# A change to a kernel

A Trainium2 kernel in raw Bass. Each change is traced through the code before it is run; then its result is given, and at the end why.

## The inputs

From the reference program:

~~~python
kernel_name = 'mk_conv_attn_hybrid_d2_conv_nhwc512_r4_dab20a'
~~~

The reference program's inputs, by name, type and shape:

~~~text
x: float32 [32, 16, 32, 128]
L0_conv_coalition: int32 [16]
L0_conv_masks: int32 [5, 16, 16]
L0_conv_agent_temporal_mask: int32 [32, 32]
L0_conv_emb_W: float32 [16, 128]
L0_conv_Wq: float32 [128, 128]
L0_conv_bq: float32 [128]
L0_conv_Wk: float32 [128, 128]
L0_conv_bk: float32 [128]
L0_conv_Wv: float32 [128, 128]
L0_conv_bv: float32 [128]
L0_conv_Wo: float32 [128, 128]
L0_conv_bo: float32 [128]
L1_attn_Wq: float32 [128, 128]
L1_attn_bq: float32 [128]
L1_attn_Wk: float32 [128, 128]
L1_attn_bk: float32 [128]
L1_attn_Wv: float32 [128, 128]
L1_attn_bv: float32 [128]
L1_ffn_router_w: float32 [128, 8]
L1_ffn_router_b: float32 [8]
L1_ffn_gate_up_proj: float32 [8, 128, 512]
L1_ffn_gate_up_proj_bias: float32 [8, 512]
L1_ffn_down_proj: float32 [8, 256, 128]
L1_ffn_down_proj_bias: float32 [8, 128]
~~~

## The kernel

This version passes the check below. Parts that the changes do not touch are left out, as marked.

~~~python
from contextlib import ExitStack
import numpy as np
import concourse.bass as bass
from concourse import mybir
F32, F16, BF16, I32 = mybir.dt.float32, mybir.dt.float16, mybir.dt.bfloat16, mybir.dt.int32
ALU = mybir.AluOpType
ACT = mybir.ActivationFunctionType
AX = mybir.AxisListType
P = 128
B, A, T, C = 32, 16, 32, 128
H, HD = 8, 16
S = 5
TILES = A * T // P
TOK = A * T
PAIRS = B // 2
# ... lines 16 to 22 stand in the diff
REGION = B * TOK + BLOCK
BLOCKS = 2 * B * TOK // BLOCK + E
TURN = 8
TURNS = BLOCKS // TURN
NOW = TURN + 2
ROW = C + 4
LN_STEPS, ROUTE_STEPS, PLACE_STEPS = 7, 22, 15
NO_SLOT = 1e6
HALF = 64
CONST = {}
def _constants():
    parts, at = {0: [], 1: []}, [0, 0]
    def put(late, name, a):
        full = np.zeros((P, a.shape[1]), np.float32)
        full[: a.shape[0]] = a
        CONST[name] = (at[late], a.shape[1])
        at[late] += a.shape[1]
        parts[late].append(full)
    r = np.arange(P)
# ... lines 42 to 47 stand in the diff
    put(1, "before", (r[:, None] < r[None, :]) * 1.0)
    put(1, "rank_of", np.tile(float(E) - np.arange(E), (P, 8)))
    put(1, "region", np.tile(np.arange(E) * float(REGION), (P, 8)))
    put(1, "block_no", np.tile(np.arange(BLOCKS) * 1.0, (P, 1)))
    tok = np.arange(B)[None, :, None] * TOK + r[:, None, None] * TILES + np.arange(TILES)[None, None, :]
    put(1, "slot1", (2.0 * tok + 1).reshape(P, -1))
    return np.concatenate(parts[0], 1), np.concatenate(parts[1], 1)
EARLY, LATE = _constants()
class Named(dict):
    def __getattr__(self, name):
        return self[name]
def const(cst, name):
    at, n = CONST[name]
    return cst[:, at:at + n]
def need(eng, sem, count):
    if isinstance(count, int) and count <= 0:
        return
    eng.wait_ge(sem, count)
def most(count, top):
    return min(count, top) if isinstance(count, int) else count
def pipelined(eng, steps, depth, unroll, work):
    def body(m, n):
        for together in work:
            running = []
            for stage, f, *args in together if isinstance(together, list) else [together]:
                if not isinstance(m, int) or 0 <= m - stage < steps:
                    running.append(f(m - stage, (n - stage) % unroll, *args) or iter(()))
            while running:
                for one in running[:2]:
                    if next(one, "end") == "end":
                        running.remove(one)
    for m in range(depth):
        body(m, m)
    with eng.Fori(0, (steps - depth) // unroll) as turn:
        for n in range(depth, depth + unroll):
            body(unroll * turn + n, n)
    for m in range(steps, steps + depth - 1):
        body(m, m)
def agent_attention(nc, cst, resid, ones16, x, coalition, masks, emb_W, Wq, bq, Wk, bk, Wv, bv, Wo, bo, consts):
    with ExitStack() as ctx:
        def sb(name, shape, dt=F32):
            return ctx.enter_context(nc.sbuf_tensor(name, shape, dt))
# ... lines 90 to 157 stand in the diff
        @block.sync
        def _(sp):
            sp.dma_start(cst[:], consts).then_inc(s.consts_in, 16)
# ... lines 161 to 167 stand in the diff
            for g, loaded in enumerate(r_in):
                part = slice(GROUP * g, GROUP * (g + 1))
                sp.dma_start(resid[:, part, :], x_tok[part].rearrange("b p c -> p b c")).then_inc(loaded, 16)
            def second_pass(m):
                for u in range(2):
                    need(sp, s.xT_psum, 2 * m + u - 1)
                    sp.dma_start(xb[:, u, :], x_tok[2 * m + u]).then_inc(x_in[u], 16)
            second_pass(0)
            with sp.Fori(1, PAIRS) as m:
                second_pass(m)
        @block.gpsimd
        def _(pool):
            g = nc.gpsimd
            g.memset(half[:], -0.5).then_inc(s.half_set, 1)
            pool.wait_ge(s.coal_in, 16)
            g.indirect_dma_start(emb16[:], None, emb_W, bass.IndirectOffsetOnAxis(ap=coal[:], axis=0)).then_inc(s.emb_in, 16)
# ... lines 184 to 308 stand in the diff
            t = nc.tensor
            def first(g):
                pe.wait_ge(r_in[g], 16)
                for b in range(GROUP * g, GROUP * (g + 1)):
                    need(pe, s.gst_done, b - 3)
                    for j in range(TILES):
                        last = t.transpose(ps[:, b % 4, j * P:(j + 1) * P], resid[:, b, j * P:(j + 1) * P], ident)
                    last.then_inc(s.gT_psum, 1)
            pe.wait_ge(s.consts_in, 16)
            first(0)
            pe.wait_ge(s.setup_v, 4)
            t.matmul(ps[:, 4, 0:S * A], mrep[:], ident[0:S * A, 0:S * A], start=True, stop=True).then_inc(s.setup_pe, 1)
# ... lines 321 to 327 stand in the diff
            pe.wait_ge(s.gst_done, B)
            for q in range(A):
                last = t.transpose(ps[0:HALF, q // 4, (q % 4) * P:(q % 4 + 1) * P], msum[:, q, :], ident)
            last.then_inc(s.setup_pe, 1)
            pe.wait_ge(s.gsum_done, 1)
            t.matmul(ps[:, 7, 0:2 * B], group, gsum[:].rearrange("p n b -> p (n b)"), start=True, stop=True).then_inc(s.gmean_psum, 1)
            pe.wait_ge(s.spread_done, 1)
            def xT(k, ring, u):
                b = 2 * k + u
                need(pe, x_in[u], 16 * k + 16)
# ... lines 338 to 441 stand in the diff
        def _(dve):
            v = nc.vector
            steps = [0]
            def step(ins):
                ins.then_inc(s.setup_v, 1)
                steps[0] += 1
                dve.wait_ge(s.setup_v, steps[0])
            dve.wait_ge(s.consts_in, 16)
            dve.wait_ge(s.masks_in, 16)
            step(v.memset(ones16[:], 1.0))
            step(v.tensor_scalar(mflt[:], mraw[:], 0.0, None, ALU.is_gt))
# ... lines 453 to 468 stand in the diff
            step(v.tensor_tensor(brow[:], ps[0:1, 6, 0:C], bo_row[:], ALU.add))
            step(v.tensor_scalar(brow[:], brow[:], WS, None, ALU.mult))
            row = brow[:].rearrange("p (o c) -> p o c", o=1).to_broadcast([1, TILES, C])
            hi, lo = (bo_hl[r:r + 1, :].rearrange("p (o c) -> p o c", o=TILES) for r in (0, 32))
            step(v.tensor_copy(hi, row))
            step(v.tensor_copy(lo, row))
            step(v.tensor_tensor(brow[:], brow[:], bo_hl[0:1, 0:C], ALU.subtract))
            step(v.tensor_copy(lo, row))
            for b in range(B):
                dve.wait_ge(s.gT_psum, b + 1)
                v.bn_stats(gst6[:, b, :], ps[:, b % 4, :]).then_inc(s.gst_done, 1)
            dve.wait_ge(s.gst_done, B)
            even, dev_even, odd, dev_odd = (gst6[:, :, n] for n in (1, 2, 4, 5))
            step(v.tensor_tensor(gtmp[:, 0, :], even, even, ALU.mult))
            step(v.tensor_tensor(gtmp[:, 1, :], odd, odd, ALU.mult))
            step(v.tensor_tensor(gtmp[:, 1, :], gtmp[:, 0, :], gtmp[:, 1, :], ALU.add))
            step(v.tensor_tensor(gtmp[:, 0, :], dev_even, dev_odd, ALU.add))
            step(v.scalar_tensor_tensor(gsum[:, 1, :], gtmp[:, 0, :], 2.0 / TOK, gtmp[:, 1, :], ALU.mult, ALU.add))
# ... lines 487 to 495 stand in the diff
            v.tensor_copy(gmean[:].rearrange("p n b -> p (n b)"), ps[:, 7, 0:2 * B]).then_inc(s.gst_done, 1)
            dve.wait_ge(s.gst_done, B + 1)
            step(v.tensor_tensor(gtmp[:, 0, :], gmean[:, 0, :], gmean[:, 0, :], ALU.mult))
            v.scalar_tensor_tensor(gtmp[:, 1, :], gmean[:, 1, :], GN_EPS, gtmp[:, 0, :], ALU.add, ALU.subtract).then_inc(s.gvar_done, 1)
            dve.wait_ge(s.rstd_done, 1)
            step(v.scalar_tensor_tensor(nmr[:], gmean[:, 0, :], -1.0, rstd[:], ALU.mult, ALU.mult))
            step(v.tensor_tensor(shift[:], embT[:].rearrange("p (o a) -> p o a", o=1).to_broadcast([P, B, A]),
                                 nmr[:].rearrange("p (b o) -> p b o", o=1).to_broadcast([P, B, A]), ALU.add))
# ... lines 504 to 542 stand in the diff
                v.reciprocal(recip[:].rearrange("p n g -> p (n g)"), bank_d).then_inc(s.recip_done, 1)
            def add(k, ring, u):
# ... lines 545 to 556 stand in the diff
    def step(ins, wait=True):
        ins.then_inc(sem, 1)
        done[0] += 1
        if wait:
            eng.wait_ge(sem, base + done[0])
    return step
def woven_chain(eng, sem, base):
    done = [0]
    def step(ins, wait=True):
        ins.then_inc(sem, 1)
        done[0] += 1
        count = base + done[0]
        yield
        if wait:
            eng.wait_ge(sem, count)
    return step
def token_mixer(nc, cst, resid, ones16, ident, late, ffn, rows_dram, Wq, bq, Wk, bk, Wv, bv, router_w, router_b,
# ... lines 574 to 576 left out
    with ExitStack() as ctx:
        def sb(name, shape, dt=F32):
            return ctx.enter_context(nc.sbuf_tensor(name, shape, dt))
# ... lines 580 to 592 left out
        half = sb("m_half", [P, 8])
# ... lines 594 to 616 left out
        ps = ctx.enter_context(nc.psum_tensor("m_ps", [P, 8, TOK], F32))
        bank_x, bank_q, banks_kv, bank_s, banks_o, bank_r = ps[:, 0], ps[:, 1], ps[:, 2:4], ps[:, 4], ps[:, 5:7], ps[:, 7]
# ... lines 619 to 626 left out
        def _(sp):
            sp.dma_start(cst[:], late).then_inc(s.late_in, 16)
            sp.dma_start(wq[:], Wq).then_inc(s.small_in, 16)
            sp.dma_start(wkv[:, 0, :], Wk).then_inc(s.small_in, 16)
            sp.dma_start(wkv[:, 1, :], Wv).then_inc(s.small_in, 16)
            sp.dma_start(wr[:], router_w).then_inc(s.small_in, 16)
            sp.dma_start(bq_col[:], bq.rearrange("(c o) -> c o", o=1)).then_inc(s.small_in, 16)
            sp.dma_start(bkv_f[:, 0, :], bk.rearrange("(o c) -> o c", o=1)).then_inc(s.small_in, 16)
            sp.dma_start(bkv_f[:, 1, :], bv.rearrange("(o c) -> o c", o=1)).then_inc(s.small_in, 16)
            sp.dma_start(rb[:], router_b.rearrange("(o e) -> o e", o=1).to_broadcast([P, E])).then_inc(s.small_in, 16)
            sp.dma_start(w1_f[:], gate_up.rearrange("e c i -> c e i")).then_inc(s.w1_in, 16)
            sp.dma_start(w2_f[:], down.rearrange("e (n i) c -> i e n c", n=2)).then_inc(s.w2_in, 16)
            sp.dma_start(b1_f[:], gate_up_bias.rearrange("(o e) i -> o (e i)", o=1)).then_inc(s.b_in, 16)
            sp.dma_start(b2_f[:], down_bias.rearrange("(o e) c -> o (e c)", o=1)).then_inc(s.b_in, 16)
            sp.wait_ge(s.set_v, 10)
            sp.dma_start(rows_dram[E * REGION:E * REGION + BLOCK].rearrange("(n p) w -> p n w", p=P), ffn["nobody"][:]).then_inc(s.nobody_in, 16)
            sp.wait_ge(s.table, 2)
            for e in range(E):
                row = sp.value_load(ffn["tail_i"][0:1, e:e + 1], min_val=e * REGION, max_val=(e + 1) * REGION - BLOCK)
                sp.dma_start(rows_dram[bass.ds(row, BLOCK)].rearrange("(n p) w -> p n w", p=P), ffn["nobody"][:]).then_inc(s.nobody_in, 16)
            sp.wait_ge(s.nobody_in, 16 * (E + 1))
        @block.gpsimd
        def _(pool):
            g = nc.gpsimd
            g.memset(half[:], -0.5).then_inc(s.set_g, 1)
# ... lines 652 to 654 left out
            def biases_low(k, ring):
# ... lines 656 to 658 left out
                g.tensor_tensor(b1_f[:], b1_f[:], b1_row[0:1, :], ALU.subtract).then_inc(s.bl_done, 1)
                g.tensor_tensor(b2_f[:], b2_f[:], b2_row[0:1, :], ALU.subtract).then_inc(s.bl_done, 1)
# ... lines 661 to 668 left out
            def send(k, ring, u):
                slot = 2 * ring + u
# ... lines 671 to 680 left out
        def _(act):
            a = nc.scalar
            act.wait_ge(s.small_in, 16 * 8)
            def weights(k, ring):
# ... lines 685 to 716 left out
            def q(k, ring, u):
                b = 2 * k + u
                need(act, s.q_psum, b + 1)
                need(act, s.qf_done, b)
                a.activation(ef[:, 0, :], bank_q, ACT.Exp, bias=bq_col[:]).then_inc(s.qe_done, 1)
                a.activation(rf[:, 0, :], bank_q, ACT.Relu, bias=bq_col[:]).then_inc(s.qe_done, 1)
# ... lines 723 to 736 left out
            def hi(k, ring, u):
                d, slot = 2 * k + u, 2 * ring + u
                need(act, s.norm2, d + 1)
                need(act, s.rows_out, 16 * 16 * (k - 1))
                dst = rows[:, slot].bitcast(F16)[:, :, 0:C]
# ... lines 742 to 750 left out
        def _(pe):
            t = nc.tensor
            pe.wait_ge(s.set_v, 13)
            def xT(k, ring, u):
# ... lines 755 to 759 left out
                for j in range(TILES):
                    last = t.transpose(bank_x[:, j * P:(j + 1) * P], xn[:, u, j * P:(j + 1) * P], ident)
                last.then_inc(s.xT, 1)
            def q(k, ring, u):
                b = 2 * k + u
                need(pe, s.xt_done, b + 1)
                need(pe, s.qe_done, 2 * b)
                t.matmul(bank_q, wq[:], xt[:, u, :], start=True, stop=True).then_inc(s.q_psum, 1)
            def k_v(k, ring, u):
# ... lines 769 to 771 left out
                for n in range(2):
                    t.matmul(banks_kv[:, n], ones16[0:64, :], bkv_hl[:].rearrange("p i c -> p (i c)"), start=True, stop=False)
                    for i in range(2):
                        j = 2 * n + i
                        last = t.matmul(banks_kv[:, n, i * 2 * C:(i + 1) * 2 * C], xt[:, u, j * P:(j + 1) * P],
                                        wkv[:].rearrange("p w c -> p (w c)"), start=False, stop=i == 1)
                last.then_inc(s.kv_psum, 1)
            def sums(k, ring, u):
# ... lines 780 to 783 left out
                for j in range(TILES):
                    last = t.matmul(bank_s[:, 0:C + 2], kf[:, u, j * P:(j + 1) * P], vo[:, u, j, :], start=j == 0, stop=j == TILES - 1)
                last.then_inc(s.s_psum, 1)
            def outs(k, ring, u):
# ... lines 788 to 791 left out
                for j in range(TILES):
                    last = t.matmul(banks_o[:, j // 2, (j % 2) * 256:(j % 2) * 256 + C + H], qf[:, u, j * P:(j + 1) * P], kv[:, u, :],
                                    start=True, stop=True)
                last.then_inc(s.o_psum, 1)
            def xT2(k, ring, u):
# ... lines 797 to 799 left out
                for j in range(TILES):
                    last = t.transpose(bank_r[:, j * P:(j + 1) * P], xn2[:, u, j * P:(j + 1) * P], ident)
                last.then_inc(s.xT2, 1)
            def logits(k, ring, u):
# ... lines 804 to 806 left out
                for j in range(TILES):
                    n = (u * TILES + j) * E
                    last = t.matmul(bank_x[:, n:n + E], xt2[:, u, j * P:(j + 1) * P], wr[:], start=True, stop=True)
# ... lines 810 to 823 left out
        def _(dve):
# ... lines 825 to 837 left out
            step(v.tensor_copy(before16[:], const(cst, "before")))
# ... lines 839 to 851 left out
            def stats(k, ring, n, sem):
# ... lines 853 to 857 left out
                for u in range(2):
                    for j in range(TILES):
                        ins = v.bn_stats(st6[:, n, u * TILES + j, :], resid[:, b + u, j * C:(j + 1) * C])
# ... lines 861 to 871 left out
            def norm(k, ring, u, n, dst, pow_done, done):
# ... lines 873 to 879 left out
                for j in range(TILES):
                    i = u * TILES + j
                    ins = v.tensor_scalar(dst[:, u, j * C:(j + 1) * C], resid[:, b, j * C:(j + 1) * C],
# ... lines 883 to 912 left out
            def lo(k, ring, u):
                d, slot = 2 * k + u, 2 * ring + u
# ... lines 915 to 918 left out
            def route(k, ring):
                step = woven_chain(dve, s.route, ROUTE_STEPS * k)
                need(dve, s.lg_psum, 2 * k + 2)
                shape = [P, 8, E]
                wide = lambda ap: ap.rearrange("p (n o) -> p n o", o=1).to_broadcast(shape)
                rank3 = rank_of.rearrange("p (n e) -> p n e", e=E)
                bias = rb[:].rearrange("p (o e) -> p o e", o=1).to_broadcast(shape)
# ... lines 926 to 939 left out
            def placed(k, ring):
                d, slot = 2 * k, 2 * ring
# ... lines 942 to 1021 left out
def experts(nc, ident, ffn, rows_dram, res_dram):
    w1_hl, b1_hl, w2_hl, b2_hl = ffn["w1_hl"], ffn["b1_hl"], ffn["w2_hl"], ffn["b2_hl"]
    with ExitStack() as ctx:
        def sb(name, shape, dt=F32):
            return ctx.enter_context(nc.sbuf_tensor(name, shape, dt))
        ident16 = sb("e_ident16", [P, P], F16)
        ones16 = sb("e_ones16", [P, BLOCK], F16)
# ... lines 1029 to 1039 left out
        ps = ctx.enter_context(nc.psum_tensor("e_ps", [P, 8, 2 * BLOCK], F32))
# ... lines 1041 to 1171 left out
            def low(k, i, j):
                need(dve, s.hh_done, k + 1)
                need(dve, s.y_psum, k - 1)
                v.tensor_tensor(hid_hl[:, i % 2, 1].rearrange("p q c -> p (q c)"), hid[:, i % 2],
                                hid_hl[:, i % 2, 0].rearrange("p q c -> p (q c)"), ALU.subtract).then_inc(s.hl_done, 1)
# ... lines 1177 to 1212 left out
def build(nc, t):
    rows_dram = nc.dram_tensor("rows", (E * REGION + BLOCK, ROW), F32, kind="Internal").ap()
    res_dram = nc.dram_tensor("results", (2 * B * TOK, C), F32, kind="Internal").ap()
    with ExitStack() as ctx:
        def sb(name, shape, dt=F32):
            return ctx.enter_context(nc.sbuf_tensor(name, shape, dt))
        early = sb("early", [P, EARLY.shape[1]])
        resid = sb("resid", [P, B, TOK])
        ones16 = sb("ones16", [P, P], F16)
# ... lines 1222 to 1233 left out
        ident = const(early, "ident")
# ... lines 1235 to 1253 left out
~~~

## The check

Each version is built for the chip and then run in the instruction-level simulator with its race detector on. The run must end, and the outputs must be finite and agree with the reference within bounds. A version can fail by a data race, a semaphore race, a deadlock, NaN or inf, wrong values, a read of memory that it has not written, or a refusal by the build. The simulator fills memory that was never written with NaN and refuses most reads of bytes that still belong to an earlier tile.

## Change 1, to the kernel above

~~~diff
--- before.py
+++ after.py
@@ -16,7 +16,6 @@
 GROUP = 4
 WS = 64.0
 GN_EPS, LN_EPS, ATT_EPS = 1e-5, 1e-5, 1e-6
-ON_DVE = 7
 TABLE_STEP = 18
 E, I = 8, 256
 BLOCK = 256
@@ -42,6 +41,8 @@
     put(0, "ident", np.eye(P))
     put(0, "block8", r[:, None] // HD == np.arange(H)[None, :])
     put(0, "group", (r[:, None] // 4 == r[None, :] // 4) / 8.0)
+    put(0, "parity", (r[:, None] // HD) % 2 == np.arange(2)[None, :])
+    put(0, "pair_of", r[:, None] // (2 * HD) == np.arange(4)[None, :])
     put(0, "eye_qk", np.tile(np.eye(A), (S, 1)))
     put(1, "block_kv", (r[:, None] // HD == r[None, :] // HD) / float(TOK))
     put(1, "block_ks", (r[:, None] // HD == np.arange(H)[None, :]) / float(TOK))
@@ -90,68 +91,54 @@
         def sem(name):
             return ctx.enter_context(nc.semaphore(name))
         x_tok = x.rearrange("b a (tl j) c -> b (a tl) (j c)", j=TILES)
-        arena = sb("arena", [P, 2 * 2 * 2 * TOK * H], F16)
-        carved = [0]
-        def carve(shape, dt=F32):
-            n = int(np.prod(shape[1:])) * 2
-            at = carved[0]
-            carved[0] += n
-            ap = arena[0:shape[0], at:at + n].bitcast(dt)
-            if len(shape) == 3:
-                ap = ap.rearrange("p (m n) -> p m n", m=shape[1])
-            return ap
         ident, group, block8 = const(cst, "ident"), const(cst, "group"), const(cst, "block8")
-        wstage = carve([P, 4, C])
-        w_f = carve([P, 4, C])
-        w_hl = sb("w_hl", [P, 2, 4, C], F16)
+        parity, pair_of = const(cst, "parity"), const(cst, "pair_of")
+        w_f = sb("w_f", [P, 4, C])
         bias0 = sb("bias0", [P, 4])
+        bq_par = sb("bq_par", [P, 2])
+        bk_pair = sb("bk_pair", [P, 4])
         bo_row = sb("bo_row", [1, C])
         brow = sb("brow", [1, C])
         bo_hl = sb("bo_hl", [64, TOK], F16)
+        inv16 = sb("inv16", [64, P], F16)
         emb16 = sb("emb16", [A, C])
         embT = sb("embT", [P, A])
         coal = sb("coal", [A, 1], I32)
         shift = sb("shift", [P, B, A])
-        gst6 = carve([P, B, 6])
-        gsum = carve([P, 2, B])
-        gmean = carve([P, 2, B])
-        gtmp = carve([P, 2, B])
-        half = carve([P, B])
+        gst6 = sb("gst6", [P, B, 6])
+        gsum = sb("gsum", [P, 2, B])
+        gmean = sb("gmean", [P, 2, B])
+        gtmp = sb("gtmp", [P, 2, B])
+        half = sb("half", [P, B])
         rstd = sb("rstd", [P, B])
-        nmr = carve([P, B])
-        mraw = carve([S * A, A], I32)
-        mflt = carve([S * A, A])
-        mrep = carve([S * A, H, A])
-        mkq = carve([P, S, A])
+        nmr = sb("nmr", [P, B])
+        mraw = sb("mraw", [S * A, A], I32)
+        mflt = sb("mflt", [S * A, A])
+        mrep = sb("mrep", [S * A, H, A])
+        mkq = sb("mkq", [P, S, A])
         msum = sb("msum", [P, A, HALF])
-        mspread = sb("mspread", [P, A // 2, P], BF16)
-        bd = arena[:].rearrange("p (n u l g h q) -> p n u l g h q", n=2, u=2, l=2, h=H, q=A)
-        bdq, bdp = bd[:, 0], bd[:, 1]
+        mspread = sb("mspread", [P, A // 2, P])
         xb = sb("xb", [P, 2, TOK])
         xi = sb("xi", [P, 2, TOK])
-        xhl = sb("xhl", [P, 2, 2, TOK], F16)
-        t32 = sb("t32", [P, 4, TOK])
-        qhl = sb("qhl", [P, 2, 2, TOK], F16)
-        khl = sb("khl", [P, 2, 2, TOK], F16)
-        vhl = sb("vhl", [P, 6, 2, TOK], F16)
+        qm = sb("qm", [P, 2, T, 2, A])
+        km = sb("km", [P, 2, T, 4, A])
+        v32 = sb("v32", [P, 6, TOK])
+        vm = sb("vm", [P, 2, TILES * H, 4, HD])
         sm = sb("sm", [P, 2, TOK])
         rmax = sb("rmax", [P, 2, T])
         pt = sb("pt", [P, 2, TOK])
-        phl = sb("phl", [P, 2, 2, TOK], F16)
+        pm = sb("pm", [P, 2, TILES * H, 2, A])
         recip = sb("recip", [P, A // 2, 2 * TILES * H])
-        rparts = sb("rparts", [P, 3, A // 2, 2 * TILES * H], BF16)
         o32 = sb("o32", [P, 2, TOK])
-        othl = sb("othl", [P, 2, 2, TOK], F16)
+        ot32 = sb("ot32", [P, 2, TOK])
         ps = ctx.enter_context(nc.psum_tensor("ps", [P, 8, TOK], F32))
         bank_xy, bank_q, bank_k, bank_vo, bank_s, bank_t, bank_d = (ps[:, n, :] for n in range(7))
         s = Named({n: sem(n) for n in """
             consts_in weights_in masks_in coal_in emb_in r0_in r1_in r2_in r3_in r4_in r5_in r6_in r7_in x0_in x1_in
             setup_v spread_done half_set setup_pe gT_psum gst_done gvar_done gsum_done gmean_psum rstd_done
-            xT_psum xi_done xh_done xl_done q_psum k_psum v_psum q32_done qh_done ql_done k32_done kh_done
-            kl_done v32_done vh_done vl_done bdq_done s_psum rmax_done sm_done e_done et_psum et_done d_psum
-            recip_done rh_done rest_done rm_done rl_done bdq_rest_done bdp_rest_done w_psum p_done ph_done pl_done
-            bdp_done o_psum o32_done ot_psum ot32_done oth_done
-            otl_done y_psum x1_done out_done""".split()})
+            xT_psum xi_done q_psum k_psum v_psum q0_done q1_done km_done v32_done vm_done
+            s_psum rmax_done sm_done e_done et_psum et_done d_psum recip_done w_psum pm_done
+            o_psum o32_done ot_psum ot32_done y_psum x1_done""".split()})
         x_in = [s.x0_in, s.x1_in]
         r_in = [s.r0_in, s.r1_in, s.r2_in, s.r3_in, s.r4_in, s.r5_in, s.r6_in, s.r7_in]
         block = ctx.enter_context(nc.Block())
@@ -161,7 +148,7 @@
             sp.dma_start(coal[:], coalition.rearrange("(a o) -> a o", o=1)).then_inc(s.coal_in, 16)
             sp.dma_start(mraw[:], masks.rearrange("s q k -> (s q) k")).then_inc(s.masks_in, 16)
             for n, w in enumerate((Wq, Wk, Wv, Wo)):
-                sp.dma_start(wstage[:, n, :], w).then_inc(s.weights_in, 16)
+                sp.dma_start(w_f[:, n, :], w).then_inc(s.weights_in, 16)
             for n, v in enumerate((bq, bk, bv)):
                 sp.dma_start(bias0[:, n:n + 1], v.rearrange("(c o) -> c o", o=1)).then_inc(s.weights_in, 16)
             sp.dma_start(bo_row[:], bo.rearrange("(o c) -> o c", o=1)).then_inc(s.weights_in, 16)
@@ -184,125 +171,60 @@
             pool.wait_ge(s.half_set, 1)
             pool.wait_ge(s.gvar_done, 1)
             g.tensor_tensor(rstd[:], gtmp[:, 1, :], half[:], ALU.pow).then_inc(s.rstd_done, 1)
-            def low(dst, full, high, full_done, high_done, done, n, free, freed):
-                need(pool, full_done, n + 1)
-                need(pool, high_done, n + 1)
-                need(pool, free, freed)
-                g.tensor_tensor(dst, full, high, ALU.subtract).then_inc(done, 1)
-            def recip_rest(k, ring):
-                need(pool, s.rh_done, k + 1)
-                g.tensor_tensor(recip[:], recip[:], rparts[:, 0], ALU.subtract).then_inc(s.rest_done, 1)
-            def recip_low(k, ring):
-                need(pool, s.rm_done, k + 1)
-                g.tensor_tensor(rparts[:, 2], recip[:], rparts[:, 1], ALU.subtract).then_inc(s.rl_done, 1)
-            def xl(k, ring, u):
-                b = 2 * k + u
-                low(xhl[:, u, 1, :], xi[:, u, :], xhl[:, u, 0, :], s.xi_done, s.xh_done, s.xl_done, b, s.v_psum, b - 1)
-            def pl(k, ring, u):
-                d = 2 * k + u
-                need(pool, s.bdp_rest_done, d - 1)
-                low(phl[:, u, 1, :], pt[:, u, :], phl[:, u, 0, :], s.p_done, s.ph_done, s.pl_done, d, s.bdp_done, d - 1)
-            def ql_kl(k, ring, u):
-                b = 2 * k + u
-                need(pool, s.bdq_rest_done, b - 1)
-                low(qhl[:, u, 1, :], t32[:, 0, :], qhl[:, u, 0, :], s.q32_done, s.qh_done, s.ql_done, b, s.bdq_done, b - 1)
-                low(khl[:, u, 1, :], t32[:, 1, :], khl[:, u, 0, :], s.k32_done, s.kh_done, s.kl_done, b, s.s_psum, b - 1)
-            def vl(k, ring, u):
-                b, slot = 2 * k + u, 2 * ring + u
-                low(vhl[:, slot, 1, :], t32[:, 2, :], vhl[:, slot, 0, :], s.v32_done, s.vh_done, s.vl_done, b, s.o_psum, b - 5)
-            def otl(k, ring, u):
-                e = 2 * k + u
-                low(othl[:, u, 1, :], t32[:, 3, :], othl[:, u, 0, :], s.ot32_done, s.oth_done, s.otl_done, e, s.y_psum, e - 1)
-            pipelined(pool, PAIRS, 4, 3, [
-                (0, xl, 0), (2, pl, 0), (0, xl, 1), (2, pl, 1), (0, ql_kl, 0), (3, otl, 0), (3, otl, 1), (0, vl, 0),
-                (0, ql_kl, 1), (1, recip_rest), (1, recip_low), (0, vl, 1),
-            ])
+            def values(k, ring, u):
+                e, slot = 2 * k + u, 2 * ring + u
+                need(pool, s.v32_done, e + 1)
+                need(pool, s.o_psum, e - 1)
+                for n in range(4):
+                    ins = g.tensor_scalar(vm[:, u, :, n, :], v32[:, slot, :].rearrange("p (n d) -> p n d", d=HD), pair_of[:, n:n + 1], None, ALU.mult)
+                ins.then_inc(s.vm_done, 1)
+            pipelined(pool, PAIRS, 4, 3, [(2, values, 0), (2, values, 1)])
         @block.scalar
         def _(act):
             a = nc.scalar
-            def xh(k, ring, u):
-                b = 2 * k + u
-                need(act, s.xi_done, b + 1)
-                need(act, s.v_psum, b - 1)
-                need(act, s.xl_done, b - 1)
-                a.activation(xhl[:, u, 0, :], xi[:, u, :], ACT.Copy).then_inc(s.xh_done, 1)
-            def spread_rest(dst, src, done):
-                for n in range(ON_DVE, H):
-                    ins = a.activation(dst[:, :, :, n, :], src.rearrange("p l (g q) -> p l g q", q=A), ACT.Copy, scale=block8[:, n:n + 1])
-                ins.then_inc(done, 1)
-            def spread_q(k, ring, u):
-                need(act, s.qh_done, 2 * k + u + 1)
-                need(act, s.ql_done, 2 * k + u + 1)
-                need(act, s.s_psum, 2 * k + u - 1)
-                spread_rest(bdq[:, u], qhl[:, u], s.bdq_rest_done)
-            def spread_p(k, ring, u):
-                need(act, s.ph_done, 2 * k + u + 1)
-                need(act, s.pl_done, 2 * k + u + 1)
-                need(act, s.o_psum, 2 * k + u - 1)
-                spread_rest(bdp[:, u], phl[:, u], s.bdp_rest_done)
-            def recip_high(k, ring):
-                need(act, s.recip_done, k + 1)
-                a.activation(rparts[:, 0], recip[:], ACT.Copy).then_inc(s.rh_done, 1)
-            def recip_middle(k, ring):
-                need(act, s.rest_done, k + 1)
-                a.activation(rparts[:, 1], recip[:], ACT.Copy).then_inc(s.rm_done, 1)
             def exp(k, ring, u):
                 c = 2 * k + u
                 need(act, s.sm_done, c + 1)
                 a.activation(sm[:, u, :], sm[:, u, :], ACT.Exp, scale=HD ** -0.5).then_inc(s.e_done, 1)
-            def ph(k, ring, u):
-                d = 2 * k + u
-                need(act, s.p_done, d + 1)
-                need(act, s.bdp_done, d - 1)
-                need(act, s.pl_done, d - 1)
-                need(act, s.bdp_rest_done, d - 1)
-                a.activation(phl[:, u, 0, :], pt[:, u, :], ACT.Copy).then_inc(s.ph_done, 1)
+            def et(k, ring, u):
+                c = 2 * k + u
+                need(act, s.et_psum, c + 1)
+                need(act, s.pm_done, c - 1)
+                a.activation(pt[:, u, :], bank_t, ACT.Copy).then_inc(s.et_done, 1)
+            def q(k, ring, u):
+                b = 2 * k + u
+                need(act, s.q_psum, b + 1)
+                need(act, s.s_psum, b - 1)
+                a.activation(qm[:, u, :, 1, :], bank_q.rearrange("p (t a) -> p t a", a=A), ACT.Identity,
+                             bias=bq_par[:, 1:2], scale=parity[:, 1:2]).then_inc(s.q1_done, 1)
+            def keys(k, ring, u):
+                b = 2 * k + u
+                need(act, s.k_psum, b + 1)
+                need(act, s.s_psum, b - 1)
+                for n in range(4):
+                    ins = a.activation(km[:, u, :, n, :], bank_k.rearrange("p (t a) -> p t a", a=A), ACT.Identity,
+                                       bias=bk_pair[:, n:n + 1], scale=pair_of[:, n:n + 1])
+                ins.then_inc(s.km_done, 1)
+            def v(k, ring, u):
+                b, slot = 2 * k + u, 2 * ring + u
+                need(act, s.v_psum, b + 1)
+                need(act, s.vm_done, b - 5)
+                a.activation(v32[:, slot, :], bank_vo, ACT.Copy).then_inc(s.v32_done, 1)
             def o(k, ring, u):
                 e = 2 * k + u
                 need(act, s.o_psum, e + 1)
                 need(act, s.ot_psum, e - 1)
-                a.activation(o32[:, u, :], bank_vo, ACT.Copy, scale=1.0 / S).then_inc(s.o32_done, 1)
-            def et(k, ring, u):
-                c = 2 * k + u
-                need(act, s.et_psum, c + 1)
-                need(act, s.ph_done, c - 1)
-                need(act, s.pl_done, c - 1)
-                a.activation(pt[:, u, :], bank_t, ACT.Copy).then_inc(s.et_done, 1)
-            def project(bank, n, bias, psum, low_done, full_done, dst, high_done, b, free, freed):
-                need(act, psum, b + 1)
-                need(act, low_done, b)
-                need(act, free, freed)
-                if bias is None:
-                    a.activation(t32[:, n, :], bank, ACT.Copy, scale=1.0 / WS).then_inc(full_done, 1)
-                    a.activation(dst, bank, ACT.Copy, scale=1.0 / WS).then_inc(high_done, 1)
-                else:
-                    a.activation(t32[:, n, :], bank, ACT.Identity, bias=bias, scale=1.0 / WS).then_inc(full_done, 1)
-                    a.activation(dst, bank, ACT.Identity, bias=bias, scale=1.0 / WS).then_inc(high_done, 1)
-            def q_k(k, ring, u):
-                b = 2 * k + u
-                need(act, s.bdq_rest_done, b - 1)
-                project(bank_q, 0, bias0[:, 0:1], s.q_psum, s.ql_done, s.q32_done, qhl[:, u, 0, :], s.qh_done, b,
-                        s.bdq_done, b - 1)
-                project(bank_k, 1, bias0[:, 1:2], s.k_psum, s.kl_done, s.k32_done, khl[:, u, 0, :], s.kh_done, b,
-                        s.s_psum, b - 1)
-            def v(k, ring, u):
-                b, slot = 2 * k + u, 2 * ring + u
-                project(bank_vo, 2, None, s.v_psum, s.vl_done, s.v32_done, vhl[:, slot, 0, :], s.vh_done, b,
-                        s.o_psum, b - 5)
+                a.activation(o32[:, u, :].rearrange("p (n h d) -> p h n d", n=4, h=H), bank_vo.rearrange("p (h n d) -> p h n d", n=4, h=H),
+                             ACT.Copy, scale=1.0 / S).then_inc(s.o32_done, 1)
             def ot(k, ring, u):
                 e = 2 * k + u
                 need(act, s.ot_psum, e + 1)
-                need(act, s.otl_done, e)
                 need(act, s.y_psum, e - 1)
-                src = bank_t.rearrange("p (t j q) -> p j q t", j=TILES, q=A)
-                a.activation(t32[:, 3, :].rearrange("p (j q t) -> p j q t", j=TILES, q=A), src, ACT.Copy).then_inc(s.ot32_done, 1)
-                a.activation(othl[:, u, 0, :].rearrange("p (j q t) -> p j q t", j=TILES, q=A), src, ACT.Copy).then_inc(s.oth_done, 1)
-            act.wait_ge(s.weights_in, 16 * 8)
+                a.activation(ot32[:, u, :], bank_t, ACT.Copy).then_inc(s.ot32_done, 1)
+            act.wait_ge(s.setup_v, TABLE_STEP)
             pipelined(act, PAIRS, 4, 3, [
-                (1, exp, 0), (3, o, 0), (0, xh, 0), (2, ph, 0), (0, xh, 1), (2, ph, 1), (1, et, 0), (1, exp, 1),
-                (0, q_k, 0), (1, et, 1), (2, spread_p, 0), (3, o, 1), (3, ot, 0), (0, spread_q, 0), (3, ot, 1),
-                (0, v, 0), (0, q_k, 1), (0, v, 1), (1, recip_high), (1, recip_middle), (0, spread_q, 1),
-                (2, spread_p, 1),
+                (1, exp, 0), (3, o, 0), (1, et, 0), (1, exp, 1), (0, q, 0), (0, keys, 0), (3, o, 1), (1, et, 1),
+                (0, v, 0), (3, ot, 0), (0, q, 1), (3, ot, 1), (0, keys, 1), (0, v, 1),
             ])
         @block.tensor
         def _(pe):
@@ -321,7 +243,7 @@
             pe.wait_ge(s.emb_in, 16)
             t.transpose(ps[:, 5, 0:A], emb16[:], ident[0:A, 0:A]).then_inc(s.setup_pe, 1)
             pe.wait_ge(s.weights_in, 16 * 8)
-            t.matmul(ps[0:1, 6, 0:C], bias0[:, 2:3], wstage[:, 3, :], start=True, stop=True).then_inc(s.setup_pe, 1)
+            t.matmul(ps[0:1, 6, 0:C], bias0[:, 2:3], w_f[:, 3, :], start=True, stop=True).then_inc(s.setup_pe, 1)
             for g in range(1, B // GROUP):
                 first(g)
             pe.wait_ge(s.setup_v, TABLE_STEP)
@@ -338,104 +260,101 @@
                 need(pe, s.xi_done, b)
                 need(pe, s.x1_done, b - 6 - u)
                 for j in range(TILES):
-                    last = t.transpose(bank_xy.rearrange("p (n j) -> p j n", j=TILES)[:, j, :], xb[:, u, j * P:(j + 1) * P], ident)
+                    at = bank_xy[:, j * P:(j + 1) * P].rearrange("p (g a) -> p a g", a=A)
+                    last = t.transpose(at, xb[:, u, j * P:(j + 1) * P], ident)
                 last.then_inc(s.xT_psum, 1)
-            def products(out, lhs, rhs, start=True, stop=True):
-                t.matmul(out, lhs[0], rhs[0], start=start, stop=False)
-                t.matmul(out, lhs[0], rhs[1], start=False, stop=False)
-                return t.matmul(out, lhs[1], rhs[0], start=False, stop=stop)
             def qk(k, ring, u):
                 c = 2 * k + u
-                need(pe, s.bdq_done, c + 1)
-                need(pe, s.bdq_rest_done, c + 1)
-                need(pe, s.kl_done, c + 1)
+                need(pe, s.q0_done, c + 1)
+                need(pe, s.q1_done, c + 1)
+                need(pe, s.km_done, c + 1)
                 need(pe, s.sm_done, c)
-                for n in range(T):
-                    last = products(bank_s[:, n * A:(n + 1) * A], [bdq[:, u, l, n] for l in range(2)],
-                                    [khl[:, u, l, n * A:(n + 1) * A] for l in range(2)])
+                for n in range(T // TILES):
+                    for j in range(TILES):
+                        at = j * (T // TILES) + n
+                        last = t.matmul(bank_s[32 * j:32 * j + 32, n * 64:(n + 1) * 64], qm[:, u, at].rearrange("p r a -> p (r a)"),
+                                        km[:, u, at].rearrange("p n a -> p (n a)"), start=True, stop=True)
                 last.then_inc(s.s_psum, 1)
             def q_k(k, ring, u):
                 b = 2 * k + u
-                need(pe, s.xl_done, b + 1)
-                x2 = [xhl[:, u, l, :] for l in range(2)]
-                need(pe, s.qh_done, b)
-                products(bank_q, [w_hl[:, l, 0, :] for l in range(2)], x2).then_inc(s.q_psum, 1)
-                need(pe, s.kh_done, b)
-                products(bank_k, [w_hl[:, l, 1, :] for l in range(2)], x2).then_inc(s.k_psum, 1)
+                need(pe, s.xi_done, b + 1)
+                need(pe, s.q0_done, b)
+                need(pe, s.q1_done, b)
+                t.matmul(bank_q, w_f[:, 0, :], xi[:, u, :], start=True, stop=True).then_inc(s.q_psum, 1)
+                need(pe, s.km_done, b)
+                t.matmul(bank_k, w_f[:, 1, :], xi[:, u, :], start=True, stop=True).then_inc(s.k_psum, 1)
             def v(k, ring, u):
                 b = 2 * k + u
-                need(pe, s.vh_done, b)
+                need(pe, s.xi_done, b + 1)
+                need(pe, s.v32_done, b)
                 need(pe, s.o32_done, 2 * k - 4)
                 for j in range(TILES):
-                    last = products(bank_vo[:, j * P:(j + 1) * P], [xhl[:, u, l, j * P:(j + 1) * P] for l in range(2)],
-                                    [w_hl[:, l, 2, :] for l in range(2)])
+                    last = t.matmul(bank_vo[:, j * P:(j + 1) * P], xi[:, u, j * P:(j + 1) * P], w_f[:, 2, :], start=True, stop=True)
                 last.then_inc(s.v_psum, 1)
             def et(k, ring, u):
                 c = 2 * k + u
                 need(pe, s.e_done, c + 1)
                 need(pe, s.et_done, c)
                 if u == 0:
-                    need(pe, s.oth_done, c - 4)
-                for j in range(TILES):
-                    last = t.transpose(bank_t[:, j * P:(j + 1) * P], sm[:, u, j * P:(j + 1) * P], ident)
+                    need(pe, s.ot32_done, c - 4)
+                for n in range(4):
+                    last = t.transpose(bank_t[:, n * P:(n + 1) * P], sm[:, u, n * P:(n + 1) * P], ident)
                 last.then_inc(s.et_psum, 1)
             def sums(k, ring):
                 need(pe, s.et_done, 2 * k + 2)
-                need(pe, s.p_done, 2 * k)
+                need(pe, s.pm_done, 2 * k)
                 e4 = pt[:].rearrange("p u (g q) -> p q u g", q=A)
-                for q in range(A):
-                    lo = HALF * (q % 2)
-                    dst = bank_d[lo:lo + HALF, (q // 2) * 64:(q // 2 + 1) * 64]
-                    last = t.matmul(dst, msum[:, q, :], e4[:, q], start=True, stop=True)
+                for n in range(A // 2):
+                    for r in range(2):
+                        q, lo = r * A // 2 + n, HALF * r
+                        last = t.matmul(bank_d[lo:lo + HALF, n * 64:(n + 1) * 64], msum[:, q, :], e4[:, q], start=True, stop=True)
                 last.then_inc(s.d_psum, 1)
             def weights(k, ring):
-                need(pe, s.rl_done, k + 1)
-                need(pe, s.p_done, 2 * k)
-                for q in range(A):
-                    lo = HALF * (q % 2)
-                    for part in range(3):
-                        last = t.matmul(ps[:, 6 + q % 2, (q // 2) * 64:(q // 2 + 1) * 64], mspread[lo:lo + S * 8, q // 2, :],
-                                        rparts[lo:lo + S * 8, part, q // 2, :], start=part == 0, stop=part == 2)
+                need(pe, s.recip_done, k + 1)
+                need(pe, s.pm_done, 2 * k)
+                for n in range(A // 2):
+                    for r in range(2):
+                        lo = HALF * r
+                        last = t.matmul(ps[:, 6 + r, n * 64:(n + 1) * 64], mspread[lo:lo + S * 8, n, :],
+                                        recip[lo:lo + S * 8, n, :], start=True, stop=True)
                 last.then_inc(s.w_psum, 1)
             def pv(k, ring, u):
-                e, slot = 2 * k + u, 2 * ring + u
-                need(pe, s.bdp_done, e + 1)
-                need(pe, s.bdp_rest_done, e + 1)
+                e = 2 * k + u
+                need(pe, s.pm_done, e + 1)
+                need(pe, s.vm_done, e + 1)
                 if u:
                     need(pe, s.o32_done, e)
                 else:
-                    need(pe, s.vh_done, most(e + 6, B))
-                    need(pe, s.vl_done, e + 2)
-                for j in range(TILES):
-                    for h in range(H):
-                        n = j * H + h
-                        last = products(bank_vo[:, n * HD:(n + 1) * HD], [bdp[:, u, l, n] for l in range(2)],
-                                        [vhl[:, slot, l, n * HD:(n + 1) * HD] for l in range(2)])
+                    need(pe, s.v32_done, most(e + 6, B))
+                for h in range(H):
+                    for j in range(TILES):
+                        n = (h // 2) * 8 + j * 2 + h % 2
+                        last = t.matmul(bank_vo[32 * j:32 * j + 32, h * 64:(h + 1) * 64], pm[:, u, n].rearrange("p r a -> p (r a)"),
+                                        vm[:, u, j * H + h].rearrange("p n d -> p (n d)"), start=True, stop=True)
                 last.then_inc(s.o_psum, 1)
             def ot(k, ring, u):
                 e = 2 * k + u
                 need(pe, s.o32_done, e + 1)
-                need(pe, s.oth_done, e)
+                need(pe, s.ot32_done, e)
                 if u == 0:
                     need(pe, s.et_done, most(e + 6, B))
-                for j in range(TILES):
-                    last = t.transpose(bank_t[:, j * P:(j + 1) * P], o32[:, u, j * P:(j + 1) * P], ident)
+                for n in range(4):
+                    at = bank_t.rearrange("p (j a n r) -> p n j r a", j=TILES, n=4, r=2)[:, n]
+                    last = t.transpose(at, o32[:, u, n * P:(n + 1) * P], ident)
                 last.then_inc(s.ot_psum, 1)
             def y(k, ring, u):
                 e = 2 * k + u
-                need(pe, s.otl_done, e + 1)
+                need(pe, s.ot32_done, e + 1)
                 need(pe, s.x1_done, e)
                 if u == 0:
                     need(pe, s.xi_done, most(e + 8, B))
-                t.matmul(bank_xy, ones16[0:64, :], bo_hl[:], start=True, stop=False)
+                t.matmul(bank_xy, inv16[:], bo_hl[:], start=True, stop=False)
                 for j in range(TILES):
-                    o = bank_xy[:, j * P:(j + 1) * P]
-                    last = products(o, [othl[:, u, l, j * P:(j + 1) * P] for l in range(2)],
-                                    [w_hl[:, l, 3, :] for l in range(2)], start=False, stop=j == TILES - 1)
+                    last = t.matmul(bank_xy[:, j * P:(j + 1) * P], ot32[:, u, j * P:(j + 1) * P], w_f[:, 3, :], start=False, stop=j == TILES - 1)
                 last.then_inc(s.y_psum, 1)
             pipelined(pe, PAIRS, 4, 3, [
-                (1, qk, 0), (3, pv, 0), (0, xT, 0), (2, weights), (0, xT, 1), (1, qk, 1), (1, et, 0), (0, q_k, 0),
-                (1, et, 1), (3, pv, 1), (3, ot, 0), (1, sums), (0, v, 0), (3, ot, 1), (0, q_k, 1), (3, y, 0),
+                (1, qk, 0), (3, pv, 0), (0, xT, 0), (2, weights), (1, qk, 1), (0, xT, 1), (1, et, 0), (0, q_k, 0),
+                (1, et, 1), (3, pv, 1), (3, ot, 0), (1, sums), (0, v, 0), (0, q_k, 1), (3, ot, 1), (3, y, 0),
                 (0, v, 1), (3, y, 1),
             ])
         @block.vector
@@ -453,16 +372,17 @@
             step(v.tensor_tensor(mflt[:], mflt[:], const(cst, "eye_qk")[0:S * A, :], ALU.max))
             step(v.tensor_copy(mrep[:], mflt[:].rearrange("p (o k) -> p o k", o=1).to_broadcast([S * A, H, A])))
             step(v.memset(bo_hl[:], 0.0))
+            step(v.memset(inv16[:], 1.0 / WS))
             dve.wait_ge(s.weights_in, 16 * 8)
-            step(v.tensor_scalar(w_f[:], wstage[:], WS, None, ALU.mult))
-            step(v.tensor_copy(w_hl[:, 0], w_f[:]))
-            step(v.tensor_tensor(w_hl[:, 1], w_f[:], w_hl[:, 0], ALU.subtract))
+            step(v.tensor_scalar(bq_par[:], parity, bias0[:, 0:1], None, ALU.mult))
+            step(v.tensor_scalar(bk_pair[:], pair_of, bias0[:, 1:2], None, ALU.mult))
             dve.wait_ge(s.setup_pe, 1)
             step(v.tensor_copy(mkq[:].rearrange("p s q -> p (s q)"), ps[:, 4, 0:S * A]))
             for n in range(8):
                 step(v.tensor_scalar(msum[:, :, n * S:(n + 1) * S], mkq[:].rearrange("p s q -> p q s"),
                                      block8[:, n:n + 1], None, ALU.mult))
             step(v.tensor_copy(msum[:, :, 8 * S:HALF], msum[:, :, 0:HALF - 8 * S]))
+            assert steps[0] == TABLE_STEP
             dve.wait_ge(s.setup_pe, 2)
             step(v.tensor_copy(embT[:], ps[:, 5, 0:A]))
             dve.wait_ge(s.setup_pe, 3)
@@ -487,9 +407,8 @@
             v.tensor_tensor(gsum[:, 0, :], even, odd, ALU.add).then_inc(s.gsum_done, 1)
             dve.wait_ge(s.setup_pe, 4)
             for q4 in range(4):
-                src = ps[0:HALF, q4, :].rearrange("p (n r c) -> p n r c", n=2, r=2)
-                for r in range(2):
-                    ins = v.tensor_copy(mspread[HALF * r:HALF * (r + 1), 2 * q4:2 * q4 + 2, :], src[:, :, r, :])
+                lo, n = HALF * (q4 // 2), 4 * (q4 % 2)
+                ins = v.tensor_copy(mspread[lo:lo + HALF, n:n + 4, :], ps[0:HALF, q4, :].rearrange("p (n c) -> p n c", n=4))
             ins.then_inc(s.spread_done, 1)
             dve.wait_ge(s.spread_done, 1)
             dve.wait_ge(s.gmean_psum, 1)
@@ -504,39 +423,33 @@
             def xi_(k, ring, u):
                 b = 2 * k + u
                 need(dve, s.xT_psum, b + 1)
-                need(dve, s.xl_done, b - 1)
-                need(dve, s.xh_done, b - 1)
-                v.scalar_tensor_tensor(xi[:, u, :].rearrange("p (t a) -> p t a", a=A), bank_xy.rearrange("p (a t) -> p t a", a=A),
+                need(dve, s.v_psum, b - 1)
+                v.scalar_tensor_tensor(xi[:, u, :].rearrange("p (t a) -> p t a", a=A), bank_xy.rearrange("p (t a) -> p t a", a=A),
                                        rstd[:, bass.ds(b, 1)],
                                        shift[:, bass.ds(b, 1), :].to_broadcast([P, T, A]), ALU.mult, ALU.add).then_inc(s.xi_done, 1)
+            def q(k, ring, u):
+                b = 2 * k + u
+                need(dve, s.q_psum, b + 1)
+                need(dve, s.s_psum, b - 1)
+                v.tensor_scalar(qm[:, u, :, 0, :], bank_q.rearrange("p (t a) -> p t a", a=A), parity[:, 0:1], bq_par[:, 0:1],
+                                ALU.mult, ALU.add).then_inc(s.q0_done, 1)
             def shifted(k, ring, u):
                 c = 2 * k + u
                 need(dve, s.s_psum, c + 1)
-                s3 = bank_s.rearrange("p (t k) -> p t k", k=A)
-                v.tensor_reduce(rmax[:, u, :], s3, AX.X, ALU.max).then_inc(s.rmax_done, 1)
+                s3 = bank_s.rearrange("p (g n k) -> p g n k", n=4, k=A)
+                v.tensor_reduce(rmax[:, u, :], bank_s.rearrange("p (t k) -> p t k", k=A), AX.X, ALU.max).then_inc(s.rmax_done, 1)
                 need(dve, s.rmax_done, c + 1)
                 need(dve, s.et_psum, c - 1)
-                v.tensor_tensor(sm[:, u, :].rearrange("p (t k) -> p t k", k=A), s3,
-                                rmax[:, u, :].rearrange("p (t o) -> p t o", o=1).to_broadcast([P, T, A]), ALU.subtract).then_inc(s.sm_done, 1)
+                v.tensor_tensor(sm[:, u, :].rearrange("p (n g k) -> p g n k", n=4, k=A), s3,
+                                rmax[:, u, :].rearrange("p (g n o) -> p g n o", n=4, o=1).to_broadcast([P, T // 4, 4, A]), ALU.subtract).then_inc(s.sm_done, 1)
             def p(k, ring, u):
                 need(dve, s.w_psum, k + 1)
-                w = ps[:, 6:8, :].rearrange("p r (n u g) -> p u g n r", n=A // 2, u=2)[:, u]
-                e4 = pt[:, u, :].rearrange("p (g n r) -> p g n r", n=A // 2, r=2)
-                v.tensor_tensor(e4, e4, w, ALU.mult).then_inc(s.p_done, 1)
-            def spread(dst, src, done):
-                for n in range(ON_DVE):
-                    ins = v.tensor_scalar(dst[:, :, :, n, :], src.rearrange("p l (g q) -> p l g q", q=A), block8[:, n:n + 1], None, ALU.mult)
-                ins.then_inc(done, 1)
-            def spread_q(k, ring, u):
-                need(dve, s.qh_done, 2 * k + u + 1)
-                need(dve, s.ql_done, 2 * k + u + 1)
-                need(dve, s.s_psum, 2 * k + u - 1)
-                spread(bdq[:, u], qhl[:, u], s.bdq_done)
-            def spread_p(k, ring, u):
-                need(dve, s.ph_done, 2 * k + u + 1)
-                need(dve, s.pl_done, 2 * k + u + 1)
                 need(dve, s.o_psum, 2 * k + u - 1)
-                spread(bdp[:, u], phl[:, u], s.bdp_done)
+                w = ps[:, 6:8, :].rearrange("p r (n u g) -> p u g (r n)", n=A // 2, u=2)[:, u]
+                e3 = pt[:, u, :].rearrange("p (g q) -> p g q", q=A)
+                for r in range(2):
+                    ins = v.scalar_tensor_tensor(pm[:, u, :, r, :], e3, parity[:, r:r + 1], w, ALU.mult, ALU.mult)
+                ins.then_inc(s.pm_done, 1)
             def reciprocals(k, ring):
                 need(dve, s.d_psum, k + 1)
                 need(dve, s.w_psum, k)
@@ -545,12 +458,12 @@
                 e = 2 * k + u
                 need(dve, s.y_psum, e + 1)
                 r = resid[:, e, :]
-                v.scalar_tensor_tensor(r, bank_xy, 1.0 / WS, r, ALU.mult, ALU.add).then_inc(s.x1_done, 1)
+                v.tensor_tensor(r, bank_xy, r, ALU.add).then_inc(s.x1_done, 1)
             for loaded in r_in:
                 dve.wait_ge(loaded, 16)
             pipelined(dve, PAIRS, 4, 3, [
-                (0, xi_, 0), (1, shifted, 0), (2, p, 0), (2, p, 1), (0, xi_, 1), (1, shifted, 1), (2, spread_p, 0),
-                (0, spread_q, 0), (1, reciprocals), (3, add, 0), (2, spread_p, 1), (3, add, 1), (0, spread_q, 1),
+                (1, shifted, 0), (0, xi_, 0), (2, p, 0), (1, shifted, 1), (0, xi_, 1), (2, p, 1), (0, q, 0),
+                (1, reciprocals), (0, q, 1), (3, add, 0), (3, add, 1),
             ])
 def chain(eng, sem, base):
     done = [0]
~~~

### Trace

1. Hunks in order.
- `ON_DVE` goes; constants `parity` [P,2] and `pair_of` [P,4] join the early block.
- The arena and hi/lo tiles go. New tensors: `w_f`, `bq_par`, `bk_pair`, `inv16`, `qm`, `km`, `v32`, `vm`, `pm`, `ot32`; `mspread` becomes F32; the semaphore list is rewritten.
- SP loads weights into `w_f`.
- Pool keeps only `values` (`v32` to `vm`).
- ACT: new `q`, `keys`, `v`, `o`, `ot`, `et`; starts on `setup_v >= TABLE_STEP`.
- PE: fp32 matmuls; `qk` and `pv` write 32-partition column tiles; new layouts in `xT`, `ot`, `sums`, `weights`; `y` seeds with `inv16`.
- DVE: three setup steps replaced by three, new `q`, `p` writes `pm`, `add` drops `1/WS`, new order.

2. Setup count. Steps: `ones16` 1, `is_gt` 2, `max` 3, `mrep` 4, `bo_hl` 5, `inv16` 6, `bq_par` 7, `bk_pair` 8, `mkq` 9, eight `msum` 10–17, copy 18. The assert `steps[0] == TABLE_STEP` holds at 18, and `pe.wait_ge(s.setup_v, 4)` still names `mrep`. ACT's wait for 18 covers `bq_par`, `bk_pair` and, through DVE's earlier `consts_in` wait, `parity` and `pair_of`. Pool reads `pair_of` after `gvar_done`, raised later on DVE.

3. Space per partition, in bytes. `resid` 65536, `qm` 8192, `km` 16384, `v32` 12288, `vm` 16384, `pm` 8192; `xb`, `xi`, `sm`, `pt`, `o32`, `ot32`, `msum`, `mspread` 4096 each = 32768; `recip`, `w_f`, `shift` 2048 each = 6144; the rest under 7000. About 173000, plus whatever `build` holds in lines left out. The old version held the arena (65536), `vhl` 12288, `t32` 8192, four hi/lo tiles 16384, `rparts` 3072, `w_hl` 2048 = 107520, against 61440 + 4096 (`ot32`) + under 8000 new. The total shrinks.

4. `bank_q` (PSUM bank 1). Before, ACT alone read it, twice. Now `q_k` on PE ends its first matmul with `.then_inc(s.q_psum, 1)`, and two engines wait on that:
- ACT `q`: `need(act, s.q_psum, b + 1)`, `need(act, s.s_psum, b - 1)`, then reads `bank_q` into `qm[:, u, :, 1, :]`.
- DVE `q`: `need(dve, s.q_psum, b + 1)`, `need(dve, s.s_psum, b - 1)`, then reads `bank_q` into `qm[:, u, :, 0, :]`.
Both read all 128 partitions and all 512 columns. Does anything order the two reads? Neither engine waits on the other's `q0_done` or `q1_done`; only PE does, in `qk` and the next `q_k`.

5. Trip m=0, by hand. Only stage 0 runs. ACT: `q0`, `keys0`, `v0`, `q1`, `keys1`, `v1`. DVE: `xi_0`, `xi_1`, `q0`, `q1`. ACT `q0` needs `setup_v` 18 (long met) and `q_psum >= 1`; `s_psum >= -1` is skipped. DVE `q0` follows `xi_1`, which needs `xT_psum >= 2` and skips `v_psum >= 0`; PE issues `xT1` before `q_k0`, so DVE can already stand at `q_psum >= 1`. One increment releases both engines onto bank 1. For b=1 the same holds at `q_psum >= 2`: ACT comes from `v0`, DVE from its `q0`, with no cross wait.

6. Middle trip m=5, b=10. ACT before `q0`: `exp0`, `o0`, `et0`, `exp1`, which waits `sm_done >= 10`, raised by DVE `shifted1`; DVE `q0` comes after that, so it gives no order. DVE before `q0`: `p1`, behind `w_psum >= 4`, which follows `recip_done` and ACT's `et` of the previous trip, earlier than ACT's `q0`. Last pair m=15, b=30, 31: same shape. The Trainium skill, PSUM — Partial Sum Buffer, states that two engines on one bank and quadrant at once collide, ScalarE read with VectorE read included, raising an error and returning wrong data. The pair is unordered on every image: a PSUM bank conflict.

7. Other banks. `bank_k`: ACT only; PE rewrites after `km_done >= b`. `bank_vo`: ACT only reads. PE order in a trip is `pv0`, `pv1`, `v0`, `v1`. At m=5: `pv0` (e=4) waits `v32_done >= 10`, all copies of k=4; `pv1` waits `o32_done >= 5`; `v0` (b=10) waits `o32_done >= 6`, both `o` of this trip; `v1` waits `v32_done >= 11`. `bank_t`: `et0` (c=8) waits `ot32_done >= 4`, `ot0` (e=4) waits `et_done >= 10`, `ot1` waits `ot32_done >= 5`. `bank_s`: `qk` waits `sm_done >= c`. Banks 6 and 7: `weights` waits `recip_done >= k+1`; `sums` (k=4) waits `pm_done >= 8`, both `p` of k=3. Each write sits behind its last reader.

8. `bank_xy`. `xT` b=10 waits `xi_done >= 10` and `x1_done >= 4` (adds e=2, 3 of trip 4); `y0` e=4 waits `xi_done >= 12`. `xi` rewrite: `need(dve, s.v_psum, b - 1)` is `v` of image b−2; its `q_k` reads come earlier on PE, and the Trainium skill's PSUM page states that matmuls complete in program order. Ordered.

9. SBUF rings. `values` stage 2, ring (n−2)%3 equals k%3, as does ACT `v` at stage 0. `v32` slot reuse: `vm_done >= b - 5` is `values` of b−6, the same slot. `vm[:, u]` and `pm[:, u]`: `o_psum >= e - 1` is `pv` of e−2. `pt[:, u]`: ACT `et` waits `pm_done >= c - 1`, `p` of c−2, which follows `w_psum` and so `sums`. `qm`, `km` wait `s_psum >= b - 1`. The body of `reciprocals` is unchanged and waits `w_psum >= k` before rewriting `recip`.

10. Cycle test in trip m. PE `qk1` needs `sm_done` from DVE `shifted0`, first on DVE. PE `xT1` needs `xi_0`, second. DVE `p0` needs `weights`, which PE issues before `qk1`. ACT `et0` (c=2m−2) needs `pm_done >= 2m-3`, DVE `p0` of this trip, reachable; `et1` needs `p1`, behind `xi_1` and `xT1`. PE `pv1` needs ACT `o0`; ACT `o1` needs `pv1`, which follows `et1` on PE, needing `exp1` only. PE `ot0` needs ACT `et1`, after `o1`. PE `q_k1` needs ACT `keys0` and DVE `q0`. ACT `q1` follows `ot0`, PE `ot1` follows `q_k1`. Every wait points backwards along this chain.

11. Operands and values. Pool touches SBUF only. DVE `p`, `add`, `shifted` take one PSUM tensor each. `qk` outputs start at partitions 0, 32, 64, 96 with M=32, each `start=True, stop=True`, so cleared bits cost nothing. Scores: `parity` times `pair_of` selects head 2n+r at row (j, r, a), column n. `y` seed: `bo_hl` rows 0 and 32 hold hi and lo of `brow * WS`, other rows zero, times 1/64 gives the bias. That F16 seed and F32 matmuls share a group; on mixed dtypes in a group, and on the multi-dim transpose output in `ot`, the Trainium skill does not say.

12. Weighing. The open builder questions of step 11 carry no finding. The waits and counts of steps 7–10 close. The ACT and DVE reads of `bank_q` are unordered on every schedule from image 0, released by the same `q_psum` increment. The forecast is a PSUM bank conflict on bank 1, reported as a data race.

Verdict before the run: it fails with a data race (chance of passing: 30 in 100).

### Result

The version failed with a data race.

~~~text
PsumBankConflict: PSUM bank conflict (core 0): Activation READ(ps) and the earlier DVE READ(ps) both use PSUM bank 1, partitions 0-31, and nothing orders them: the earlier instruction is DVE instruction #75 and engine Activation is only synchronized with DVE instructions through #73.
Prior Instruction I-2857 : DVE TensorScalarPtr wait:S[q_psum]>=1 out=[dt.float32@qm_set:[[2048, 128], [32, 32], [1, 16]]] in=[dt.float32@ps_set+512:[[4096, 128], [1, 512]], dt.float32@early_set+264:[[286, 128], [1, 1]], dt.float32@bq_par_set:[[2, 128], [1, 1]]] op0=AluOpType.mult reverse0=False op1=AluOpType.add reverse1=False apply_transpose=False is_tensor_scalar_addr=False is_scalar_tensor_tensor=False is_tensor_tensor_scan=False negate_second_output=False  update:S[q0_done]++1
Current Instruction I-233 : ACT Activation wait:S[q_psum]>=1 out=[dt.float32@qm_set+16:[[2048, 128], [32, 32], [1, 16]]] in=[dt.float32@ps_set+512:[[4096, 128], [1, 512]], dt.float32@bq_par_set+1:[[2, 128], [1, 1]], dt.float32@early_set+265:[[286, 128], [1, 1]], 0] func=ActivationFunctionType.Identity  update:S[q1_done]++1
~~~

## Trying a fix

Steps 4 to 6 found this: `q_psum` at 1 releases DVE I-2857 and Activation I-233 onto bank 1, and Activation knows DVE only through #73, not #75. A repair can order the reads; Activation waiting on `q0_done` does so for every image.

~~~diff
--- before.py
+++ after.py
@@ -195,4 +195,5 @@
                 b = 2 * k + u
                 need(act, s.q_psum, b + 1)
+                need(act, s.q0_done, b + 1)
                 need(act, s.s_psum, b - 1)
                 a.activation(qm[:, u, :, 1, :], bank_q.rearrange("p (t a) -> p t a", a=A), ACT.Identity,
~~~

Count `b + 1` puts each Activation read after the DVE read of the same image, and PE already waits for both before rewriting bank 1. The new risk is a cycle. DVE `q` 0 sits behind `p` 1, hence PE `pv` 1, which needs only Activation `o` 0, `et` 0 and `exp` 1. DVE `q` 1 also needs Activation `et` 1 and `keys` 0. All precede the new waits, so no cycle appears; hidden value or builder faults remain the main doubt. Chance of passing: 84 in 100.

The patched version passed the check.

The pass confirms that the added `q0_done` wait orders the two reads in the simulator, and that no deadlock or value fault was hidden behind them; the patched version was not run on a chip. The patch cures the fault and gives up the overlap of the two reads for one image. A DVE wait on `q1_done` would order the same two reads from the other side; it was not run. The forecast's "needs only" omits Activation `exp` 0, through PE `et` 0; it too precedes the wait.

## Why change 1 failed

The rule comes from the message, and the Trainium skill, PSUM — Partial Sum Buffer, agrees: two engines may not use one bank and quadrant at once, reads against reads included. On a chip an overlap raises `PSUM_COLLISION` and mostly returns wrong data.

Before the change, both loop reads of `bank_q` stood on ACT's one in-order queue, so no pair of engines read it together. The change put one of the two reads on DVE and no wait between them.

The trace in hindsight. Step 4 decided it, and step 5 placed the pair at image 0.

Step 3 miscounted: the old version had five hi/lo tiles (`xhl`, `qhl`, `khl`, `phl`, `othl`), 20480 bytes, which makes its sum 111616 and not 107520; its conclusion that the total shrinks stands. With `early` (1144 bytes) and `ones16` (256 bytes), whose lines in `build` are printed, its "rest" is 7460 bytes and not under 7000; the total of about 173000 stands. It also leaned on left-out lines of `build`.

Step 6 leaves out that DVE `p1` at m=5 also waits `o_psum >= 6`, raised by PE `pv1` of that trip. That puts DVE `q0` behind ACT `exp1`, but still not before or after ACT `q0`. Step 10 leaves out the same kind of wait in `p`. It also says that PE `et1` needs `exp1` only, but `et1` waits `et_done >= c` too, raised by ACT `et0`, which precedes `exp1` on ACT. The order found there stands.

The patched version leaves `y` and `ot` untouched and passes, so the doubts of step 11 (F16 seed with F32 matmuls in one group, the multi-dim transpose output) are settled for the build and the simulator; on a chip they are not run.

To carry over. When ScalarE and VectorE both read the same quadrant of one PSUM bank, check that a semaphore chain orders the two reads; waiting on the same matmul increment releases both at once, and reads collide too. Reads of different banks, or of different quadrants of one bank, do not collide.
